# A change to a kernel

A Trainium2 kernel in raw Bass. Each change is traced through the code before it is run; then its result is given, and at the end why.

## The inputs

From the reference program:

~~~python
kernel_name = 'mk_xattn_seq_d1_seqx_r2_0bd140'
~~~

The reference program's inputs, by name, type and shape:

~~~text
x: float32 [16, 512, 512]
ctx_1024: float32 [16, 512, 512]
mask_BxSxS2_ik1: int32 [16, 512, 512]
L0_xattn_Wq: float32 [512, 512]
L0_xattn_bq: float32 [512]
L0_xattn_Wk: float32 [512, 512]
L0_xattn_bk: float32 [512]
L0_xattn_Wv: float32 [512, 512]
L0_xattn_bv: float32 [512]
L0_xattn_Wo: float32 [512, 512]
L0_xattn_bo: float32 [512]
L0_xattn_ln_g: float32 [512]
L0_xattn_ln_b: float32 [512]
~~~

## The kernel

This version passes the check below.

~~~python
from contextlib import ExitStack
import concourse.bass as bass
from concourse import mybir
FP32 = mybir.dt.float32
FP32R = mybir.dt.float32r
BF16 = mybir.dt.bfloat16
INT32 = mybir.dt.int32
ALU = mybir.AluOpType
ACT = mybir.ActivationFunctionType
AX = mybir.AxisListType
NB = 16
L = 512
H = 512
P = 128
NH = 16
D = H // NH
HG = P // D
NG = NH // HG
NC = L // P
NK = H // P
EPS = 1e-5
SCALE = float(D) ** -0.5
MASKED = -1.0e9
BPS = NG * NC
SPS = BPS * HG
STEPS = NB * SPS
LEAD = 3
SEQS_PER_TURN = 2
TURN = SEQS_PER_TURN * SPS
START = -10 * HG
END = STEPS + 6 * HG
FULL = 16
class Plan:
    TILES = {0: ("K", 0, 2), 1: ("O", -1, 0), 2: ("O", -1, 1), 3: ("O", -1, 2), 4: ("O", -1, 3),
             5: ("Q", 0, 2), 6: ("K", 0, 3), 7: ("Q", 0, 3),
             8: ("V", 1, 0), 9: ("V", 1, 1), 10: ("V", 1, 2), 11: ("V", 1, 3),
             12: ("K", 1, 0), 13: ("Q", 1, 0), 14: ("K", 1, 1), 15: ("Q", 1, 1)}
    def __init__(self):
        self.at = {}
        for block in range(START // HG, END // HG):
            kind, seq, n = self.TILES[block % BPS]
            seq += block // BPS
            if 0 <= seq < NB:
                self.at[block] = (kind, seq, n)
    def tile(self, block):
        return self.at.get(block)
    def count(self, kinds, block):
        return sum(1 for b, t in self.at.items() if b <= block and t[0] in kinds)
    def before(self, block):
        return max((b for b in self.at if b < block), default=None)
    def block_of(self, kind, seq, n):
        return next((b for b, t in self.at.items() if t == (kind, seq, n)), None)
PLAN = Plan()
def items_with(step):
    return min(step + 1, STEPS) + (max(0, (step - 3) // SPG) if step >= 3 else 0)
SPG = NC * HG
def items_with_recip(group):
    return items_with((group + 1) * SPG + 2) + 1
def by_vector(step):
    return step % HG == HG - 1
def copies_scalar(step):
    full, rest = divmod(step + 1, HG)
    return full * (HG - 1) + min(rest, HG - 1)
def copies_vector(step):
    return (step + 1) // HG
def xattn_program(nc, x, xT, cT, mask, WqT, WkT, WvT, WoT, bq, bk, bv, bo, ln_g, ln_b, out):
    with ExitStack() as ctx:
        def sb(name, shape, dt=FP32):
            return ctx.enter_context(nc.sbuf_tensor(name, shape, dt))
        def bank(name):
            return ctx.enter_context(nc.psum_tensor(name, [P, L], FP32))
        w_hi = {n: sb(f"w{n}_hi", [P, NK, H], FP32R) for n in "qkv"}
        w_lo = {n: sb(f"w{n}_lo", [P, NK, H], FP32R) for n in "qkv"}
        wo = sb("wo", [P, NK, H])
        c_hi, c_lo = sb("c_hi", [P, NK, L], FP32R), sb("c_lo", [P, NK, L], FP32R)
        x_hi, x_lo = sb("x_hi", [P, NK, L], FP32R), sb("x_lo", [P, NK, L], FP32R)
        raw = sb("raw", [P, NK, L])
        q_hi, q_lo = sb("q_hi", [P, L], FP32R), sb("q_lo", [P, L], FP32R)
        k_hi, k_lo = sb("k_hi", [P, L], FP32R), sb("k_lo", [P, L], FP32R)
        q_stack = sb("q_stack", [P, 2 * HG, L], FP32R)
        k_stack = sb("k_stack", [P, 2 * HG, L], FP32R)
        v = sb("v", [P, 2, NC, H])
        bias = sb("bias", [P, 2, NC, L], BF16)
        probs = sb("probs", [P, 2, L])
        probsT = sb("probsT", [P, 2, NC, HG, P])
        sums = sb("sums", [P, 2, SPG])
        recip = sb("recip", [P, SPG])
        recip_wide = sb("recip_wide", [P, SPG, D])
        recipT = sb("recipT", [P, L])
        ctxT = sb("ctxT", [P, NG, L])
        rows = sb("rows", [P, NC, L])
        negmax = sb("negmax", [P, 8])
        ident = sb("ident", [P, P])
        ident_bf = sb("ident_bf", [P, P], BF16)
        bq_s, bk_s, bv_s = sb("bq_s", [P, NG]), sb("bk_s", [P, NG]), sb("bv_s", [P, NG])
        bo_all = sb("bo_all", [P, H])
        g_all, b_all = sb("g_all", [P, H]), sb("b_all", [P, H])
        stats = sb("stats", [P, 2, 6])
        moments = sb("moments", [P, 2, 2])
        rstd = sb("rstd", [P, 2])
        eps_t, half_t = sb("eps_t", [P, 1]), sb("half_t", [P, 1])
        score_bank = [bank(f"score_bank{n}") for n in range(4)]
        trans_bank = [bank(f"trans_bank{n}") for n in range(2)]
        ctx_bank = bank("ctx_bank")
        proj_bank = bank("proj_bank")
        per_turn = {}
        def sem(name, turn=0):
            s = ctx.enter_context(nc.semaphore(name))
            per_turn[name] = turn
            return s, name
        blocks, groups = TURN // HG, TURN // SPG
        weights_loaded = [sem(f"weights_loaded{n}") for n in range(4)]
        consts_loaded = sem("consts_loaded")
        consts_made = sem("consts_made")
        start_chain = sem("start_chain")
        weights_split = sem("weights_split")
        wo_bv = sem("wo_bv")
        scores_ready = sem("scores_ready", TURN)
        transposed = sem("transposed", TURN + groups)
        ctx_summed = sem("ctx_summed", blocks)
        projected = sem("projected", blocks)
        probs_ready = sem("probs_ready", TURN)
        probsT_scalar = sem("probsT_scalar", TURN - blocks)
        recipT_ready = sem("recipT_ready", groups)
        hi_ready = sem("hi_ready", groups * 2)
        v_ready = sem("v_ready", SEQS_PER_TURN * NC)
        max_ready = sem("max_ready", TURN)
        probsT_vector = sem("probsT_vector", blocks)
        recip_small = sem("recip_small", groups)
        recip_ready = sem("recip_ready", groups)
        ctx_ready = sem("ctx_ready", groups)
        lo_ready = sem("lo_ready", groups * 2)
        row_sum = sem("row_sum", SEQS_PER_TURN * NC)
        row_stats = sem("row_stats", SEQS_PER_TURN * NC)
        stats_seen = sem("stats_seen")
        row_moments = sem("row_moments", SEQS_PER_TURN * NC)
        row_normed = sem("row_normed", SEQS_PER_TURN * NC)
        hi_split = sem("hi_split", SEQS_PER_TURN * NK * 2)
        bias_ready = sem("bias_ready", SEQS_PER_TURN * NC)
        rows_biased = sem("rows_biased", SEQS_PER_TURN * NC)
        eps_added = sem("eps_added", SEQS_PER_TURN * NC)
        rstd_ready = sem("rstd_ready", SEQS_PER_TURN * NC)
        row_scaled = sem("row_scaled", SEQS_PER_TURN * NC)
        row_done = sem("row_done", SEQS_PER_TURN * NC)
        lo_split = sem("lo_split", SEQS_PER_TURN * NK * 2)
        raw_loaded = [sem(f"raw_loaded{n}", SEQS_PER_TURN * 3 * FULL) for n in range(NK)]
        rows_loaded = [sem(f"rows_loaded{n}", SEQS_PER_TURN * FULL) for n in range(NC)]
        rows_stored = [sem(f"rows_stored{n}", SEQS_PER_TURN * FULL) for n in range(NC)]
        STACKED = 3 * HG * FULL
        q_stacked = [sem(f"q_stacked{n}", groups // 2 * STACKED) for n in range(2)]
        k_stacked = [sem(f"k_stacked{n}", groups // 2 * STACKED) for n in range(2)]
        def wait(eng, s, n, turn):
            if n <= 0:
                return
            sem_, name = s
            eng.wait_ge(sem_, n if turn is None else turn * per_turn[name] + n)
        def wait_all(eng, waits, turn):
            if turn is not None:
                waits = [(s, eng.to_reg(turn * per_turn[s[1]] + n)) for s, n in waits]
                turn = None
            for s, n in waits:
                if not isinstance(n, int) or n > 0:
                    eng.wait_ge(s[0], n)
        def walk(eng, body):
            for step in range(START, TURN):
                body(step, None)
            with eng.Fori(0, STEPS // TURN - 2) as turn:
                for step in range(TURN, 2 * TURN):
                    body(step, turn)
            for step in range(STEPS - TURN, END):
                body(step, None)
        def walk_sequences(eng, body):
            for seq in range(-1, SEQS_PER_TURN):
                body(seq, None)
            with eng.Fori(0, STEPS // TURN - 2) as turn:
                for seq in range(SEQS_PER_TURN, 2 * SEQS_PER_TURN):
                    body(seq, turn)
            for seq in range(NB - SEQS_PER_TURN, NB + 1):
                body(seq, None)
        def seq_of(seq, turn):
            return seq if turn is None else turn * SEQS_PER_TURN + seq
        def split_block(which, n, seq):
            first = {"c": 6 * HG + 3, "x": 8 * HG, "mask": 10 * HG}[which]
            return (seq - 1) * SPS + first + n
        block = ctx.enter_context(nc.Block())
        @block.sync
        def _(sp):
            for n, (w, dst) in enumerate(((WvT, v[:, 1]), (WkT, w_stage(probsT)),
                                          (WqT, ctxT[:, :, :]), (WoT, wo[:, :, :]))):
                sp.dma_start(dst, w.rearrange("(t p) n -> p t n", p=P)).then_inc(
                    weights_loaded[n][0], FULL)
            for dst, src in ((bq_s, bq), (bk_s, bk), (bv_s, bv), (bo_all, bo), (g_all, ln_g),
                             (b_all, ln_b)):
                sp.dma_start(dst[:, :], src).then_inc(consts_loaded[0], FULL)
            def load_raw(which, src, seq, turn):
                use = {"c": 0, "x": 1, "mask": 2}[which]
                for t in range(NK):
                    if which == "c":
                        wait(sp, bias_ready, NC * seq - NC + t + 1 if seq else 0, turn)
                    else:
                        wait(sp, lo_split, 2 * NK * seq + (use - 1) * NK + t + 1, turn)
                    dst = raw[:, t] if which != "mask" else raw[:, t].bitcast(INT32)
                    sp.dma_start(dst, src[bass.ds(seq_of(seq, turn), 1), t * P:(t + 1) * P, :]
                                 .rearrange("a p n -> (a p) n")).then_inc(raw_loaded[t][0], FULL)
            def stack(kind, seq, group, turn):
                n = seq * NG + group
                at = PLAN.block_of(kind, seq, group)
                wait_all(sp, ((hi_ready, PLAN.count("QK", at)), (lo_ready, PLAN.count("QK", at)),
                              (scores_ready, (n - 1) * SPG)), turn)
                hi, lo, dst, done = ((q_hi, q_lo, q_stack, q_stacked) if kind == "Q"
                                     else (k_hi, k_lo, k_stack, k_stacked))
                order = (hi, lo, hi) if kind == "Q" else (hi, hi, lo)
                for h in range(HG):
                    for part, src in enumerate(order):
                        sp.dma_start(
                            dst[part * D:(part + 1) * D, (n % 2) * HG + h, :].bitcast(FP32),
                            src[h * D:(h + 1) * D, :].bitcast(FP32)).then_inc(
                            done[n % 2][0], FULL)
            def load_rows(seq, turn):
                for j in range(NC):
                    wait(sp, rows_stored[j], FULL * seq, turn)
                    sp.dma_start(rows[:, j], x[bass.ds(seq_of(seq, turn), 1), j * P:(j + 1) * P, :]
                                 .rearrange("a p n -> (a p) n")).then_inc(rows_loaded[j][0], FULL)
            def store_row(seq, j, turn):
                wait(sp, row_done, seq * NC + j + 1, turn)
                sp.dma_start(out[bass.ds(seq_of(seq, turn), 1), j * P:(j + 1) * P, :]
                             .rearrange("a p n -> (a p) n"), rows[:, j]).then_inc(
                    rows_stored[j][0], FULL)
            def sequence(seq, turn):
                here, before, after = 0 <= seq < NB, seq >= 1, seq + 1 < NB
                if before:
                    load_rows(seq - 1, turn)
                if after:
                    load_raw("c", cT, seq + 1, turn)
                if here:
                    stack("K", seq, 2, turn)
                if before:
                    for j in range(NC - 1):
                        store_row(seq - 1, j, turn)
                if here:
                    stack("Q", seq, 2, turn)
                if before:
                    store_row(seq - 1, NC - 1, turn)
                if here:
                    stack("K", seq, 3, turn)
                if after:
                    load_raw("x", xT, seq + 1, turn)
                if here:
                    stack("Q", seq, 3, turn)
                if after:
                    load_raw("mask", mask, seq + 1, turn)
                    for group in range(2):
                        stack("K", seq + 1, group, turn)
                        stack("Q", seq + 1, group, turn)
            walk_sequences(sp, sequence)
            for j in range(NC):
                sp.wait_ge(rows_stored[j][0], FULL * NB)
        @block.gpsimd
        def _(pool):
            nc.gpsimd.memset(ident[:, :], 0.0).then_inc(consts_made[0], 1)
            nc.gpsimd.memset(eps_t[:, :], EPS).then_inc(consts_made[0], 1)
            nc.gpsimd.memset(half_t[:, :], -0.5).then_inc(consts_made[0], 1)
            pool.wait_ge(consts_made[0], 3)
            nc.gpsimd.affine_select(out=ident[:, :], in_=ident[:, :], compare_op=ALU.not_equal,
                                    fill=1.0, base=0, pattern=[[-1, P]],
                                    channel_multiplier=1).then_inc(consts_made[0], 1)
            pool.wait_ge(consts_made[0], 4)
            nc.gpsimd.tensor_copy(ident_bf[:, :], ident[:, :]).then_inc(consts_made[0], 1)
            pool.wait_ge(start_chain[0], 4)
            def sequence(seq, turn):
                if seq >= 1:
                    for j in range(NC):
                        wait(pool, rows_loaded[j], FULL * seq, turn)
                        nc.gpsimd.tensor_tensor(rows[:, j], rows[:, j], bo_all[:, :],
                                                ALU.add).then_inc(rows_biased[0], 1)
                    for j in range(NC):
                        n = (seq - 1) * NC + j
                        wait(pool, row_moments, n + 1, turn)
                        wait(pool, row_normed, n - 1, turn)
                        nc.gpsimd.tensor_tensor(rstd[:, j % 2:j % 2 + 1], moments[:, j % 2, 1:2],
                                                eps_t[:, :], ALU.add).then_inc(eps_added[0], 1)
                        wait(pool, eps_added, n + 1, turn)
                        nc.gpsimd.tensor_tensor(rstd[:, j % 2:j % 2 + 1], rstd[:, j % 2:j % 2 + 1],
                                                half_t[:, :], ALU.pow).then_inc(rstd_ready[0], 1)
                        wait(pool, row_normed, n + 1, turn)
                        nc.gpsimd.tensor_tensor(rows[:, j], rows[:, j], g_all[:, :],
                                                ALU.mult).then_inc(row_scaled[0], 1)
                        wait(pool, row_scaled, n + 1, turn)
                        nc.gpsimd.tensor_tensor(rows[:, j], rows[:, j], b_all[:, :],
                                                ALU.add).then_inc(row_done[0], 1)
                if seq + 1 < NB:
                    for use, (hi, lo) in enumerate(((c_hi, c_lo), (x_hi, x_lo))):
                        for t in range(NK):
                            n = 2 * NK * (seq + 1) + use * NK + t
                            wait(pool, hi_split, n + 1, turn)
                            nc.gpsimd.tensor_tensor(lo[:, t], raw[:, t], hi[:, t].bitcast(FP32),
                                                    ALU.subtract).then_inc(lo_split[0], 1)
            walk_sequences(pool, sequence)
        @block.scalar
        def _(act):
            def step_(step, turn):
                blk, head = divmod(step, HG)
                tile = PLAN.tile(blk)
                if head == HG - 1 and tile and tile[0] != "O":
                    kind, seq, n = tile
                    wait(act, projected, PLAN.count("QKVO", blk), turn)
                    if kind == "V":
                        wait(act, ctx_summed, (seq - 1) * BPS, turn)
                        nc.scalar.copy(v[:, seq % 2, n], proj_bank[:, :]).then_inc(v_ready[0], 1)
                    else:
                        hi, b_, done = ((q_hi, bq_s, q_stacked) if kind == "Q"
                                        else (k_hi, bk_s, k_stacked))
                        g = seq * NG + n - 1
                        wait(act, done[g % 2], (g // 2 + 1) * STACKED, turn)
                        nc.scalar.activation(hi[:, :], proj_bank[:, :], ACT.Identity,
                                             bias=b_[:, n:n + 1]).then_inc(hi_ready[0], 1)
                s = step + 1
                if 0 <= s < STEPS:
                    wait(act, max_ready, s + 1, turn)
                    wait(act, transposed, items_with(s - 2) if s >= 2 else 0, turn)
                    g, at = divmod(s, SPG)
                    if at == 0:
                        wait(act, recip_small, g - 1, turn)
                    nc.scalar.activation(probs[:, s % 2], score_bank[s % 4][:, :], ACT.Exp,
                                         bias=negmax[:, s % 8:s % 8 + 1],
                                         accum_out=sums[:, g % 2, at:at + 1]).then_inc(
                        probs_ready[0], 1)
                if 0 <= step < STEPS and not by_vector(step):
                    copy_transposed(act, step, turn)
                if step % SPG == 2 and step > SPG and step // SPG <= NB * NG:
                    g = step // SPG - 1
                    wait(act, transposed, items_with_recip(g), turn)
                    wait(act, ctx_ready, g, turn)
                    nc.scalar.copy(recipT[:, :], trans_bank[(items_with_recip(g) - 1) % 2][:, :]
                                   ).then_inc(recipT_ready[0], 1)
            def copy_transposed(eng, step, turn):
                blk, head = divmod(step, HG)
                wait(act, transposed, items_with(step), turn)
                wait(act, ctx_summed, blk - 1, turn)
                nc.scalar.copy(probsT[:, blk % 2, :, head, :],
                               trans_bank[(items_with(step) - 1) % 2][:, :].rearrange(
                                   "p (c q) -> p c q", c=NC)).then_inc(probsT_scalar[0], 1)
            act.wait_ge(start_chain[0], 4)
            walk(act, step_)
        @block.vector
        def _(dve):
            dve.wait_ge(weights_loaded[0][0], FULL)
            split_weight(nc, dve, w_hi["v"], w_lo["v"], v[:, 1], weights_split, 1)
            dve.wait_ge(weights_loaded[1][0], FULL)
            split_weight(nc, dve, w_hi["k"], w_lo["k"], w_stage(probsT), weights_split, 3)
            dve.wait_ge(weights_loaded[2][0], FULL)
            nc.vector.tensor_scalar(ctxT[:, :, :], ctxT[:, :, :], SCALE, None,
                                    ALU.mult).then_inc(start_chain[0], 1)
            dve.wait_ge(consts_loaded[0], 6 * FULL)
            nc.vector.tensor_scalar(bq_s[:, :], bq_s[:, :], SCALE, None,
                                    ALU.mult).then_inc(start_chain[0], 1)
            dve.wait_ge(start_chain[0], 2)
            split_weight(nc, dve, w_hi["q"], w_lo["q"], ctxT[:, :, :], weights_split, 5)
            nc.vector.tensor_copy(recip_wide[:, :, :].rearrange("p (g a) d -> p g (a d)", g=NG),
                                  bv_s[:, :].unsqueeze(2).to_broadcast([P, NG, P])).then_inc(
                start_chain[0], 1)
            dve.wait_ge(wo_bv[0], 1)
            nc.vector.tensor_tensor(bo_all[:, :], proj_bank[:, :], bo_all[:, :],
                                    ALU.add).then_inc(start_chain[0], 1)
            def step_(step, turn):
                blk, head = divmod(step, HG)
                seq = blk // BPS
                tile, last = PLAN.tile(blk), PLAN.tile(blk - 1)
                if step % SPG == 0 and 1 <= step // SPG <= NB * NG:
                    g = step // SPG - 1
                    wait(dve, probs_ready, (g + 1) * SPG, turn)
                    wait(dve, recip_ready, g, turn)
                    nc.vector.reciprocal(recip[:, :], sums[:, g % 2]).then_inc(recip_small[0], 1)
                s = step + 2
                if 0 <= s < STEPS:
                    wait(dve, scores_ready, s + 1, turn)
                    wait(dve, probs_ready, s - 7, turn)
                    nc.vector.tensor_reduce(negmax[:, s % 8:s % 8 + 1], score_bank[s % 4][:, :],
                                            AX.X, ALU.max, negate=True).then_inc(max_ready[0], 1)
                if step % SPG == 0 and 1 <= step // SPG <= NB * NG:
                    wait(dve, recip_small, g + 1, turn)
                    wait(dve, transposed, items_with_recip(g - 1) if g else 0, turn)
                    nc.vector.tensor_copy(recip_wide[:, :, :], recip[:, :].unsqueeze(2)
                                          .to_broadcast([P, SPG, D])).then_inc(recip_ready[0], 1)
                if step % SPG == HG and 1 <= step // SPG <= NB * NG:
                    g = step // SPG - 1
                    wait(dve, ctx_summed, (g + 1) * NC, turn)
                    wait(dve, recipT_ready, g + 1, turn)
                    if g % NG == 0:
                        wait(dve, projected, PLAN.count("QKVO", blk - 1), turn)
                    nc.vector.tensor_tensor(ctxT[:, g % NG], ctx_bank[:, :], recipT[:, :],
                                            ALU.mult).then_inc(ctx_ready[0], 1)
                if head == HG - 1 and tile and tile[0] in "QK":
                    kind, seq_t, n = tile
                    hi, lo, b_, done = ((q_hi, q_lo, bq_s, q_stacked) if kind == "Q"
                                        else (k_hi, k_lo, bk_s, k_stacked))
                    g = seq_t * NG + n - 1
                    wait(dve, hi_ready, PLAN.count("QK", blk), turn)
                    wait(dve, done[g % 2], (g // 2 + 1) * STACKED, turn)
                    nc.vector.scalar_tensor_tensor(
                        out=lo[:, :], in0=proj_bank[:, :], scalar=b_[:, n:n + 1],
                        in1=hi[:, :].bitcast(FP32), op0=ALU.add,
                        op1=ALU.subtract).then_inc(lo_ready[0], 1)
                if head == HG - 1 and tile and tile[0] == "O":
                    n = tile[1] * NC + tile[2]
                    wait(dve, projected, PLAN.count("QKVO", blk), turn)
                    wait(dve, rows_biased, n + 1, turn)
                    nc.vector.tensor_tensor(rows[:, tile[2]], proj_bank[:, :], rows[:, tile[2]],
                                            ALU.add).then_inc(row_sum[0], 1)
                if 0 <= step < STEPS and by_vector(step):
                    wait(dve, transposed, items_with(step), turn)
                    wait(dve, ctx_summed, blk - 1, turn)
                    nc.vector.tensor_copy(probsT[:, blk % 2, :, head, :],
                                          trans_bank[(items_with(step) - 1) % 2][:, :].rearrange(
                                              "p (c q) -> p c q", c=NC)).then_inc(
                        probsT_vector[0], 1)
                if last and last[0] == "O":
                    j = last[2]
                    n = last[1] * NC + j
                    if head == 0:
                        wait(dve, row_sum, n + 1, turn)
                        wait(dve, row_moments, n - 1, turn)
                        nc.vector.bn_stats(stats[:, j % 2], rows[:, j]).then_inc(row_stats[0], 1)
                    if head == 1:
                        wait(dve, row_stats, n + 1, turn)
                        wait(dve, row_normed, n - 1, turn)
                        dve.sem_inc(stats_seen[0], 1)
                        nc.vector.bn_aggr(moments[:, j % 2], stats[:, j % 2]).then_inc(
                            row_moments[0], 1)
                    if head == 3:
                        wait(dve, row_moments, n + 1, turn)
                        wait(dve, rstd_ready, n + 1, turn)
                        nc.vector.tensor_scalar(rows[:, j], rows[:, j], moments[:, j % 2, 0:1],
                                                rstd[:, j % 2:j % 2 + 1], ALU.subtract,
                                                ALU.mult).then_inc(row_normed[0], 1)
                for which, hi in (("c", c_hi), ("x", x_hi), ("mask", None)):
                    for t in range(NK):
                        for to in (seq, seq + 1):
                            if not 0 <= to < NB or split_block(which, t, to) != step:
                                continue
                            use = {"c": 0, "x": 1, "mask": 2}[which]
                            wait(dve, raw_loaded[t], FULL * (3 * to + use + 1), turn)
                            if which == "mask":
                                wait(dve, scores_ready, (to - 1) * SPS, turn)
                                nc.vector.tensor_scalar(
                                    bias[:, to % 2, t], raw[:, t].bitcast(INT32), 0.0, MASKED,
                                    ALU.is_equal, ALU.mult).then_inc(bias_ready[0], 1)
                            else:
                                wait(dve, projected, PLAN.count("QKVO", PLAN.block_of(
                                    "K" if which == "c" else "Q", to - 1, NG - 1)) if to else 0,
                                    turn)
                                nc.vector.tensor_copy(hi[:, t], raw[:, t]).then_inc(
                                    hi_split[0], 1)
            walk(dve, step_)
        @block.tensor
        def _(pe):
            pe.wait_ge(consts_made[0], 5)
            pe.wait_ge(weights_loaded[3][0], FULL)
            pe.wait_ge(start_chain[0], 3)
            for t in range(NK):
                last = nc.tensor.matmul(proj_bank[:, :], recip_wide[:, t * 4:(t + 1) * 4, :]
                                        .rearrange("p a d -> p (a d)"), wo[:, t],
                                        start=t == 0, stop=t == NK - 1)
            last.then_inc(wo_bv[0], 1)
            pe.wait_ge(start_chain[0], 4)
            pe.wait_ge(weights_split[0], 6)
            def bank_is_free(item, turn):
                if item < 3:
                    return
                for s in copied_before[item - 2]:
                    wait(pe, s[0], s[1], turn)
            def scores(s, turn):
                g, at = divmod(s, SPG)
                c, h = divmod(at, HG)
                slot = (g % 2) * HG + h
                wait(pe, probs_ready, s - 3, turn)
                if at == 0:
                    wait(pe, q_stacked[g % 2], (g // 2 + 1) * STACKED, turn)
                    wait(pe, k_stacked[g % 2], (g // 2 + 1) * STACKED, turn)
                    if g % NG == 0:
                        wait(pe, bias_ready, (g // NG + 1) * NC, turn)
                out_ = score_bank[s % 4][:, :]
                nc.tensor.matmul(out_, q_stack[0:3 * D, slot, c * P:(c + 1) * P],
                                 k_stack[0:3 * D, slot, :], start=True, stop=False)
                nc.tensor.matmul(out_, ident_bf[:, :], bias[:, (g // NG) % 2, c], start=False,
                                 stop=True).then_inc(scores_ready[0], 1)
            def projection(blk, head, turn):
                tile = PLAN.tile(blk)
                if not tile or head == HG - 1:
                    return
                kind, seq, n = tile
                if head == 0:
                    b = PLAN.before(blk)
                    if b is not None:
                        k = PLAN.tile(b)[0]
                        s = {"Q": lo_ready, "K": lo_ready, "V": v_ready, "O": row_sum}[k]
                        wait(pe, s, PLAN.count("QK" if k in "QK" else k, b), turn)
                cols = slice(n * P, (n + 1) * P)
                if kind == "O":
                    if head == 0:
                        wait(pe, ctx_ready, (seq + 1) * NG, turn)
                    parts = [(ctxT[:, t, cols], wo[:, t], t) for t in range(NK)]
                    share = ((0, 2), (2, 3), (3, 4))[head]
                else:
                    hi, lo = (x_hi, x_lo) if kind == "Q" else (c_hi, c_lo)
                    wh, wl = w_hi[kind.lower()], w_lo[kind.lower()]
                    parts = []
                    for t in range(NK):
                        a, b_, u, w = ((hi, lo, wh, wl) if kind == "V" else (wh, wl, hi, lo))
                        parts += [(a[:, t, cols], u[:, t], t), (b_[:, t, cols], u[:, t], t),
                                  (a[:, t, cols], w[:, t], t)]
                    share = (4 * head, 4 * head + 4)
                for m in range(*share):
                    a, u, t = parts[m]
                    if kind != "O" and m % 3 == 0:
                        at = 2 * NK * seq + (NK if kind == "Q" else 0) + t + 1
                        if (kind, n) in (("V", 0), ("Q", 0)):
                            wait(pe, lo_split, at, turn)
                    last = nc.tensor.matmul(proj_bank[:, :], a, u, start=m == 0,
                                            stop=m == len(parts) - 1)
                if share[1] == len(parts):
                    last.then_inc(projected[0], 1)
            def transposes(step, turn):
                item = items_with(step)
                wait(pe, probs_ready, step + 1, turn)
                bank_is_free(item, turn)
                for c in range(NC):
                    last = nc.tensor.transpose(trans_bank[(item - 1) % 2][:, c * P:(c + 1) * P],
                                               probs[:, step % 2, c * P:(c + 1) * P], ident[:, :])
                last.then_inc(transposed[0], 1)
            def recip_transposes(g, turn):
                item = items_with_recip(g)
                wait(pe, recip_ready, g + 1, turn)
                bank_is_free(item, turn)
                for c in range(NC):
                    last = nc.tensor.transpose(
                        trans_bank[(item - 1) % 2][:, c * P:(c + 1) * P],
                        recip_wide[:, c * HG:(c + 1) * HG, :].rearrange("p a d -> p (a d)"),
                        ident[:, :])
                last.then_inc(transposed[0], 1)
            def context(blk, kc, turn):
                g, c = divmod(blk, NC)
                if kc == 0:
                    wait(pe, probsT_scalar, copies_scalar(blk * HG + HG - 1), turn)
                    wait(pe, probsT_vector, copies_vector(blk * HG + HG - 1), turn)
                    if c == 0:
                        wait(pe, ctx_ready, g, turn)
                        if g % NG == 0:
                            wait(pe, v_ready, (g // NG + 1) * NC, turn)
                for h in range(HG):
                    col = (g % NG * HG + h) * D
                    last = nc.tensor.matmul(
                        ctx_bank[h * D:(h + 1) * D, c * P:(c + 1) * P],
                        v[:, (g // NG) % 2, kc, col:col + D], probsT[:, blk % 2, kc, h, :],
                        start=kc == 0, stop=kc == NC - 1)
                if kc == NC - 1:
                    last.then_inc(ctx_summed[0], 1)
            copied_before = {}
            for s in range(STEPS):
                copied_before[items_with(s)] = [(probsT_vector, copies_vector(s)) if by_vector(s)
                                                else (probsT_scalar, copies_scalar(s))]
            for g in range(NB * NG):
                copied_before[items_with_recip(g)] = [(recipT_ready, g + 1)]
            def step_(step, turn):
                blk, head = divmod(step, HG)
                if 0 <= step + LEAD < STEPS:
                    scores(step + LEAD, turn)
                projection(blk, head, turn)
                if 0 <= step < STEPS:
                    transposes(step, turn)
                if 1 <= blk <= STEPS // HG:
                    context(blk - 1, head, turn)
                if step % SPG == 2 and step > SPG and step // SPG <= NB * NG:
                    recip_transposes(step // SPG - 1, turn)
            walk(pe, step_)
def w_stage(probsT):
    return probsT[:, :, :, :, :].rearrange("p a c h q -> p (a c h q)")[:, 0:NK * H].rearrange(
        "p (t n) -> p t n", t=NK)
def split_weight(nc, dve, hi, lo, src, done, count):
    nc.vector.tensor_copy(hi[:, :, :], src).then_inc(done[0], 1)
    dve.wait_ge(done[0], count)
    nc.vector.tensor_tensor(lo[:, :, :], src, hi[:, :, :].bitcast(FP32),
                            ALU.subtract).then_inc(done[0], 1)
def kernel(x, ctx_1024, mask_BxSxS2_ik1, L0_xattn_Wq, L0_xattn_bq, L0_xattn_Wk, L0_xattn_bk,
           L0_xattn_Wv, L0_xattn_bv, L0_xattn_Wo, L0_xattn_bo, L0_xattn_ln_g, L0_xattn_ln_b):
    import numpy as np
    import concourse.bacc as bacc
    from concourse.bass_utils import run_bass_kernel_spmd
    def a(t):
        return np.asarray(t)
    def columns(t):
        return np.ascontiguousarray(a(t).reshape(NG, P).T)
    def everywhere(t):
        return np.ascontiguousarray(np.broadcast_to(a(t), (P, H)))
    ins = {
        "x_dram": np.ascontiguousarray(a(x)),
        "xT_dram": np.ascontiguousarray(a(x).transpose(0, 2, 1)),
        "cT_dram": np.ascontiguousarray(a(ctx_1024).transpose(0, 2, 1)),
        "mask_dram": np.ascontiguousarray(a(mask_BxSxS2_ik1)),
        "WqT_dram": np.ascontiguousarray(a(L0_xattn_Wq).T),
        "WkT_dram": np.ascontiguousarray(a(L0_xattn_Wk).T),
        "WvT_dram": np.ascontiguousarray(a(L0_xattn_Wv).T),
        "WoT_dram": np.ascontiguousarray(a(L0_xattn_Wo).T),
        "bq_dram": columns(L0_xattn_bq),
        "bk_dram": columns(L0_xattn_bk),
        "bv_dram": columns(L0_xattn_bv),
        "bo_dram": everywhere(L0_xattn_bo),
        "ln_g_dram": everywhere(L0_xattn_ln_g),
        "ln_b_dram": everywhere(L0_xattn_ln_b),
    }
    nc = bacc.Bacc("TRN2", target_bir_lowering=False, num_devices=1)
    aps = [nc.dram_tensor(n, t.shape, mybir.dt.from_np(t.dtype), kind="ExternalInput").ap()
           for n, t in ins.items()]
    aps.append(nc.dram_tensor("out_dram", (NB, L, H), FP32, kind="ExternalOutput").ap())
    xattn_program(nc, *aps)
    r = run_bass_kernel_spmd(nc, [ins], core_ids=[0])
    return r.results[0]["out_dram"]
~~~

## The check

Each version is built for the chip and then run in the instruction-level simulator with its race detector on. The run must end, and the outputs must be finite and agree with the reference within bounds. A version can fail by a data race, a semaphore race, a deadlock, NaN or inf, wrong values, a read of memory that it has not written, or a refusal by the build. The simulator fills memory that was never written with NaN and refuses most reads of bytes that still belong to an earlier tile.

## Change 1, to the kernel above

~~~diff
--- before.py
+++ after.py
@@ -4,6 +4,7 @@
 FP32 = mybir.dt.float32
 FP32R = mybir.dt.float32r
 BF16 = mybir.dt.bfloat16
+FP8 = mybir.dt.float8e5
 INT32 = mybir.dt.int32
 ALU = mybir.AluOpType
 ACT = mybir.ActivationFunctionType
@@ -20,7 +21,8 @@
 NK = H // P
 EPS = 1e-5
 SCALE = float(D) ** -0.5
-MASKED = -1.0e9
+ROOT = float(2 ** 15)
+MASKED = -ROOT * ROOT
 BPS = NG * NC
 SPS = BPS * HG
 STEPS = NB * SPS
@@ -80,7 +82,7 @@
         q_stack = sb("q_stack", [P, 2 * HG, L], FP32R)
         k_stack = sb("k_stack", [P, 2 * HG, L], FP32R)
         v = sb("v", [P, 2, NC, H])
-        bias = sb("bias", [P, 2, NC, L], BF16)
+        bias = sb("bias", [P, 2, NC, L], FP8)
         probs = sb("probs", [P, 2, L])
         probsT = sb("probsT", [P, 2, NC, HG, P])
         sums = sb("sums", [P, 2, SPG])
@@ -91,7 +93,13 @@
         rows = sb("rows", [P, NC, L])
         negmax = sb("negmax", [P, 8])
         ident = sb("ident", [P, P])
-        ident_bf = sb("ident_bf", [P, P], BF16)
+        ident_root = sb("ident_root", [P, P], BF16)
+        col_sum = recip_wide[0:1, :, :].rearrange("p a d -> p (a d)")
+        col_full = recipT[0:1, :]
+        col_bias = sb("col_bias", [1, L], FP32R)
+        agreed, uniform = sb("agreed", [1, 1]), sb("uniform", [1, 1])
+        differ = sb("differ", [1, 1], INT32)
+        roots = sb("roots", [P, 1], BF16)
         bq_s, bk_s, bv_s = sb("bq_s", [P, NG]), sb("bk_s", [P, NG]), sb("bv_s", [P, NG])
         bo_all = sb("bo_all", [P, H])
         g_all, b_all = sb("g_all", [P, H]), sb("b_all", [P, H])
@@ -99,6 +107,7 @@
         moments = sb("moments", [P, 2, 2])
         rstd = sb("rstd", [P, 2])
         eps_t, half_t = sb("eps_t", [P, 1]), sb("half_t", [P, 1])
+        root_t = sb("root_t", [P, 1])
         score_bank = [bank(f"score_bank{n}") for n in range(4)]
         trans_bank = [bank(f"trans_bank{n}") for n in range(2)]
         ctx_bank = bank("ctx_bank")
@@ -119,6 +128,8 @@
         transposed = sem("transposed", TURN + groups)
         ctx_summed = sem("ctx_summed", blocks)
         projected = sem("projected", blocks)
+        tensor_held = sem("tensor_held")
+        cols_summed = sem("cols_summed", SEQS_PER_TURN)
         probs_ready = sem("probs_ready", TURN)
         probsT_scalar = sem("probsT_scalar", TURN - blocks)
         recipT_ready = sem("recipT_ready", groups)
@@ -132,11 +143,18 @@
         lo_ready = sem("lo_ready", groups * 2)
         row_sum = sem("row_sum", SEQS_PER_TURN * NC)
         row_stats = sem("row_stats", SEQS_PER_TURN * NC)
-        stats_seen = sem("stats_seen")
+        vector_held = sem("vector_held")
         row_moments = sem("row_moments", SEQS_PER_TURN * NC)
         row_normed = sem("row_normed", SEQS_PER_TURN * NC)
         hi_split = sem("hi_split", SEQS_PER_TURN * NK * 2)
         bias_ready = sem("bias_ready", SEQS_PER_TURN * NC)
+        cols_taken = sem("cols_taken", SEQS_PER_TURN)
+        cols_full = sem("cols_full", SEQS_PER_TURN)
+        cols_agree = sem("cols_agree", SEQS_PER_TURN)
+        cols_counted = sem("cols_counted", SEQS_PER_TURN)
+        uniform_ready = sem("uniform_ready", SEQS_PER_TURN)
+        differ_ready = sem("differ_ready", SEQS_PER_TURN)
+        col_bias_ready = sem("col_bias_ready", SEQS_PER_TURN)
         rows_biased = sem("rows_biased", SEQS_PER_TURN * NC)
         eps_added = sem("eps_added", SEQS_PER_TURN * NC)
         rstd_ready = sem("rstd_ready", SEQS_PER_TURN * NC)
@@ -149,6 +167,7 @@
         STACKED = 3 * HG * FULL
         q_stacked = [sem(f"q_stacked{n}", groups // 2 * STACKED) for n in range(2)]
         k_stacked = [sem(f"k_stacked{n}", groups // 2 * STACKED) for n in range(2)]
+        bias_stacked = [sem(f"bias_stacked{n}", groups // 2 * HG * FULL) for n in range(2)]
         def wait(eng, s, n, turn):
             if n <= 0:
                 return
@@ -216,6 +235,12 @@
                             dst[part * D:(part + 1) * D, (n % 2) * HG + h, :].bitcast(FP32),
                             src[h * D:(h + 1) * D, :].bitcast(FP32)).then_inc(
                             done[n % 2][0], FULL)
+                if kind == "K":
+                    wait(sp, col_bias_ready, seq + 1, turn)
+                    for h in range(HG):
+                        sp.dma_start(k_stack[3 * D:3 * D + 1, (n % 2) * HG + h, :].bitcast(FP32),
+                                     col_bias[:, :].bitcast(FP32)).then_inc(
+                            bias_stacked[n % 2][0], FULL)
             def load_rows(seq, turn):
                 for j in range(NC):
                     wait(sp, rows_stored[j], FULL * seq, turn)
@@ -265,7 +290,14 @@
                                     fill=1.0, base=0, pattern=[[-1, P]],
                                     channel_multiplier=1).then_inc(consts_made[0], 1)
             pool.wait_ge(consts_made[0], 4)
-            nc.gpsimd.tensor_copy(ident_bf[:, :], ident[:, :]).then_inc(consts_made[0], 1)
+            nc.gpsimd.memset(root_t[:, :], ROOT).then_inc(consts_made[0], 1)
+            pool.wait_ge(consts_made[0], 5)
+            nc.gpsimd.tensor_tensor(ident_root[:, :], ident[:, :], root_t[:, :].to_broadcast([P, P]),
+                                    ALU.mult).then_inc(consts_made[0], 1)
+            nc.gpsimd.memset(roots[:, :], ROOT).then_inc(consts_made[0], 1)
+            pool.wait_ge(consts_made[0], 7)
+            nc.gpsimd.memset(q_stack[3 * D:3 * D + 1, :, :].bitcast(FP32), 1.0).then_inc(
+                consts_made[0], 1)
             pool.wait_ge(start_chain[0], 4)
             def sequence(seq, turn):
                 if seq >= 1:
@@ -331,6 +363,8 @@
                     g = step // SPG - 1
                     wait(act, transposed, items_with_recip(g), turn)
                     wait(act, ctx_ready, g, turn)
+                    if g % NG == 2 and g // NG + 1 < NB:
+                        wait(act, col_bias_ready, g // NG + 2, turn)
                     nc.scalar.copy(recipT[:, :], trans_bank[(items_with_recip(g) - 1) % 2][:, :]
                                    ).then_inc(recipT_ready[0], 1)
             def copy_transposed(eng, step, turn):
@@ -424,7 +458,7 @@
                     if head == 1:
                         wait(dve, row_stats, n + 1, turn)
                         wait(dve, row_normed, n - 1, turn)
-                        dve.sem_inc(stats_seen[0], 1)
+                        dve.sem_inc(vector_held[0], 1)
                         nc.vector.bn_aggr(moments[:, j % 2], stats[:, j % 2]).then_inc(
                             row_moments[0], 1)
                     if head == 3:
@@ -433,6 +467,8 @@
                         nc.vector.tensor_scalar(rows[:, j], rows[:, j], moments[:, j % 2, 0:1],
                                                 rstd[:, j % 2:j % 2 + 1], ALU.subtract,
                                                 ALU.mult).then_inc(row_normed[0], 1)
+                if blk % BPS == 11 and head == HG - 1 and 0 <= seq + 1 < NB:
+                    mask_columns(seq + 1, turn)
                 for which, hi in (("c", c_hi), ("x", x_hi), ("mask", None)):
                     for t in range(NK):
                         for to in (seq, seq + 1):
@@ -442,19 +478,49 @@
                             wait(dve, raw_loaded[t], FULL * (3 * to + use + 1), turn)
                             if which == "mask":
                                 wait(dve, scores_ready, (to - 1) * SPS, turn)
+                                dve.sem_inc(vector_held[0], 1)
                                 nc.vector.tensor_scalar(
-                                    bias[:, to % 2, t], raw[:, t].bitcast(INT32), 0.0, MASKED,
-                                    ALU.is_equal, ALU.mult).then_inc(bias_ready[0], 1)
+                                    bias[:, to % 2, t], raw[:, t].bitcast(INT32), 0.0, -ROOT,
+                                    ALU.is_equal, ALU.mult, saturate=False).then_inc(bias_ready[0], 1)
                             else:
                                 wait(dve, projected, PLAN.count("QKVO", PLAN.block_of(
                                     "K" if which == "c" else "Q", to - 1, NG - 1)) if to else 0,
                                     turn)
                                 nc.vector.tensor_copy(hi[:, t], raw[:, t]).then_inc(
                                     hi_split[0], 1)
+            def mask_columns(to, turn):
+                wait(dve, cols_summed, to + 1, turn)
+                if to:
+                    wait(dve, transposed, items_with_recip((to - 1) * NG + 1), turn)
+                nc.vector.tensor_copy(col_sum, proj_bank[0:1, :]).then_inc(cols_taken[0], 1)
+                wait(dve, cols_taken, to + 1, turn)
+                wait(dve, ctx_ready, (to - 1) * NG + 2 if to else 0, turn)
+                nc.vector.tensor_scalar(col_full, col_sum, L * MASKED, None,
+                                        ALU.is_equal).then_inc(cols_full[0], 1)
+                wait(dve, cols_full, to + 1, turn)
+                nc.vector.scalar_tensor_tensor(out=col_sum, in0=col_sum, scalar=0.0,
+                                               in1=col_full, op0=ALU.is_equal,
+                                               op1=ALU.add).then_inc(cols_agree[0], 1)
+                wait(dve, cols_agree, to + 1, turn)
+                nc.vector.tensor_reduce(agreed[:, :], col_sum, AX.X,
+                                        ALU.add).then_inc(cols_counted[0], 1)
+                wait(dve, cols_counted, to + 1, turn)
+                nc.vector.tensor_scalar(uniform[:, :], agreed[:, :], float(L), None,
+                                        ALU.is_equal).then_inc(uniform_ready[0], 1)
+                wait(dve, scores_ready, (to - 1) * SPS + 1 if to else 0, turn)
+                nc.vector.tensor_scalar(differ[:, :], agreed[:, :], float(L), None,
+                                        ALU.is_lt).then_inc(differ_ready[0], 1)
+                wait(dve, uniform_ready, to + 1, turn)
+                if to:
+                    g = to * NG - 1
+                    wait(dve, bias_stacked[g % 2], (g // 2 + 1) * HG * FULL, turn)
+                nc.vector.tensor_scalar(col_bias[:, :], col_full, uniform[:, :], MASKED,
+                                        ALU.mult, ALU.mult).then_inc(col_bias_ready[0], 1)
             walk(dve, step_)
         @block.tensor
         def _(pe):
-            pe.wait_ge(consts_made[0], 5)
+            masks_differ = pe.alloc_register("masks_differ")
+            pe.wait_ge(consts_made[0], 8)
             pe.wait_ge(weights_loaded[3][0], FULL)
             pe.wait_ge(start_chain[0], 3)
             for t in range(NK):
@@ -473,17 +539,34 @@
                 g, at = divmod(s, SPG)
                 c, h = divmod(at, HG)
                 slot = (g % 2) * HG + h
-                wait(pe, probs_ready, s - 3, turn)
                 if at == 0:
                     wait(pe, q_stacked[g % 2], (g // 2 + 1) * STACKED, turn)
                     wait(pe, k_stacked[g % 2], (g // 2 + 1) * STACKED, turn)
+                    wait(pe, bias_stacked[g % 2], (g // 2 + 1) * HG * FULL, turn)
                     if g % NG == 0:
-                        wait(pe, bias_ready, (g // NG + 1) * NC, turn)
+                        wait(pe, differ_ready, g // NG + 1, turn)
+                        pe.sem_inc(tensor_held[0], 1)
+                        pe.reg_load(masks_differ, differ[0:1, 0:1])
                 out_ = score_bank[s % 4][:, :]
-                nc.tensor.matmul(out_, q_stack[0:3 * D, slot, c * P:(c + 1) * P],
-                                 k_stack[0:3 * D, slot, :], start=True, stop=False)
-                nc.tensor.matmul(out_, ident_bf[:, :], bias[:, (g // NG) % 2, c], start=False,
-                                 stop=True).then_inc(scores_ready[0], 1)
+                rows_ = 3 * D + 1
+                q_, k_ = q_stack[0:rows_, slot, c * P:(c + 1) * P], k_stack[0:rows_, slot, :]
+                with pe.If_ne(masks_differ, 0):
+                    wait(pe, probs_ready, s - 3, turn)
+                    nc.tensor.matmul(out_, q_, k_, start=True, stop=False)
+                    nc.tensor.matmul(out_, ident_root[:, :], bias[:, (g // NG) % 2, c], start=False,
+                                     stop=True).then_inc(scores_ready[0], 1)
+                with pe.Else():
+                    wait(pe, probs_ready, s - 3, turn)
+                    nc.tensor.matmul(out_, q_, k_, start=True, stop=True).then_inc(
+                        scores_ready[0], 1)
+            def sum_columns(to, turn):
+                wait(pe, v_ready, (to + 1) * NC, turn)
+                wait(pe, bias_ready, (to + 1) * NC, turn)
+                pe.sem_inc(tensor_held[0], 1)
+                for c in range(NC):
+                    last = nc.tensor.matmul(proj_bank[0:1, :], roots[:, :], bias[:, to % 2, c],
+                                            start=c == 0, stop=c == NC - 1)
+                last.then_inc(cols_summed[0], 1)
             def projection(blk, head, turn):
                 tile = PLAN.tile(blk)
                 if not tile or head == HG - 1:
@@ -491,7 +574,9 @@
                 kind, seq, n = tile
                 if head == 0:
                     b = PLAN.before(blk)
-                    if b is not None:
+                    if blk % BPS == 12:
+                        wait(pe, cols_taken, seq + 1, turn)
+                    elif b is not None:
                         k = PLAN.tile(b)[0]
                         s = {"Q": lo_ready, "K": lo_ready, "V": v_ready, "O": row_sum}[k]
                         wait(pe, s, PLAN.count("QK" if k in "QK" else k, b), turn)
@@ -566,6 +651,8 @@
                 if 0 <= step + LEAD < STEPS:
                     scores(step + LEAD, turn)
                 projection(blk, head, turn)
+                if blk % BPS == 11 and head == HG - 1 and 0 <= blk // BPS + 1 < NB:
+                    sum_columns(blk // BPS + 1, turn)
                 if 0 <= step < STEPS:
                     transposes(step, turn)
                 if 1 <= blk <= STEPS // HG:
~~~

### Trace

1. Hunks in order.
- Constants: adds `FP8`; `ROOT` = 2^15, `MASKED` = -2^30.
- `bias` becomes FP8, 8192 to 4096 bytes per partition.
- New buffers `ident_root`, `col_bias` (2048 bytes), `agreed`, `uniform`, `differ`, `roots`, `root_t`. `col_sum` aliases row 0 of `recip_wide`, `col_full` row 0 of `recipT`.
- New semaphores: `tensor_held`, `cols_summed`, `cols_taken`, `cols_full`, `cols_agree`, `cols_counted`, `uniform_ready`, `differ_ready`, `col_bias_ready`, `bias_stacked`; `stats_seen` is renamed `vector_held`.
- SP: four DMAs of `col_bias` into `k_stack` row 96 per K stack.
- Pool: constants, and ones in `q_stack` row 96.
- ACT: a wait before some `recipT` copies.
- DVE: FP8 mask write; `mask_columns` at block 11, head 3.
- PE: `reg_load`, If/Else in `scores`, `sum_columns` into `proj_bank`, changed wait for block 12.

2. Arithmetic. HG=4, NG=NC=NK=4, SPG=16, BPS=16, SPS=64, TURN=128, STEPS=1024. -2^15 is a power of two inside e5m2's range, so FP8 holds it exactly, as bf16 does for `ROOT`. A masked entry contributes -2^30. A column sum over 512 masked rows is -2^39, exactly `L * MASKED`. Partial sums are multiples of 2^30, at most 512 of them, exact in fp32. An unmasked column gives 0 or -0.0, and `is_equal` with 0.0 accepts both. So `agreed` is 512 exactly when every column is all masked or all open. A mixed column gives less, `uniform`=0, `differ`=1.

3. Both branches. Differ=0: row 96 of the 97-row matmul adds 1.0 * (-2^30) on masked columns. Differ=1: `col_bias` is a zero and the second matmul adds the mask. Each branch has one start, one stop and one `scores_ready` increment. Could the changed magnitude harm a fully masked row? At 2^30 the fp32 spacing is 64 or more, as near 1e9, so small scores vanish in both versions.

4. Constants on Pool. Increments: three memsets, affine_select 4, `root_t` 5, then `wait_ge(...,5)`, `ident_root` 6, `roots` 7, wait 7, the `q_stack` memset 8. PE waits for 8. Row 96 is outside the stacking DMAs' rows 0..95, so nothing overwrites the ones. Partition 96 starts a quadrant.

5. `proj_bank`. For `to`=0, step -17 is block -5, and -5 mod 16 = 11 with seq -1. The V tile is finished by PE at head 2 and copied by ACT at the start of head 3. `wait(pe, v_ready, (to + 1) * NC)` is 4, so the bank is free. `bias_ready` 4 comes from DVE steps -24..-21. DVE reads after `cols_summed`. At block 12 PE waits `cols_taken, seq + 1`; that tile is `("K", 1, 0)`, whose seq equals `to`, so the count is `to`+1. The dropped `v_ready` wait is covered inside `sum_columns`. The collision rule in the Trainium skill's PSUM page (two engines, same bank and quadrant) is met by these waits.

6. Could step 11/3 deadlock? PE waits for V from ACT; ACT's preceding work needs transposes that PE issued at earlier steps. DVE's vector copy waits for transposes(step), which PE issues after `sum_columns`, and DVE owes it only earlier `bias_ready`. Then DVE takes the sum and PE's block 12 proceeds. PE's scores just before block 12's projection need `probs_ready` 48 for s=51 (sequence-relative), made at ACT's step 46, whose maximum DVE made earlier. No cycle.

7. `recip_wide` alias. For `to`=1, `mask_columns` runs at step 47. The last full write was at step 32 for g=1, transposed by PE at step 34. The wait is `items_with_recip((to - 1) * NG + 1)`, g=1: matching. The next write at step 48 rewrites all of it after DVE waited `cols_counted`, which covers the last read of `col_sum`. For `to`=0, the opening bv matmul finished before `wait_ge(wo_bv[0], 1)`.

8. `recipT` alias. The g=1 copy at step 34 is read at step 36; `ctx_ready` 2 is what DVE waits for. ACT's next write is g=2 at step 50, which now waits `col_bias_ready, g // NG + 2` = 2, that is `to`=1 done. For g=62, 15+1 is not below 16 and no `mask_columns` exists, so the skip is right. For `to`=0, ACT's g=0 copy is behind scores, which are behind `bias_stacked` and so `col_bias_ready` 1.

9. `col_bias` overwrite. At `to`=1 it waits `bias_stacked[1]` for g=3, count (1+1)*64=128: groups 1 and 3. Are group 2's reads, on `bias_stacked[0]`, ordered? DVE at step 47 already waited `scores_ready` 50; PE's scores for s=32 waited `bias_stacked[0]` at 128. Closed, transitively. The Trainium skill's DMA page warns that two DMAs in flight on one semaphore may fill each other's count. Group n+2's DMAs follow `scores_ready, (n - 1) * SPG` for their own n, hence PE's wait on the full earlier count. No intermediate value within a group is waited for.

10. `differ` and the register. DVE writes `differ` for `to` after `scores_ready` at (to-1)*64+1; PE's `reg_load` for `to`-1 precedes that first score in its stream. PE loads after `differ_ready` `to`+1. First load is at s=0, before any branch. In the loop, steps 128.. give s=131.., using the value loaded at s=128 in the prologue; the next loads are at s=192 and s=256. `agreed` and `uniform` rewrites follow the previous sequence's readers through PE's scores and DVE's waits.

11. FP8 `bias` slot `to%2`. It was last read by scores of `to`-2 and by `sum_columns(to-2)`. `scores_ready, (to - 1) * SPS` covers both, the latter being earlier in PE order.

12. Turn counts. `col_bias_ready` etc. are 2 per turn. `bias_stacked` is 4 groups * 4 DMAs * 16 = 256 = `groups // 2 * HG * FULL`. `to` is 0,1,2 in the prologue, 3..14 in the loop, 15 in the epilogue.

13. SP order. `stack("K", seq + 1, 0)` issues its copies, then waits `col_bias_ready`, made at block 11 before block 12's K tile. K group 2 and 3 waits find the count met. The DMA into row 96 reuses a slot only after scores of group n-2.

14. Legality. One-partition DVE inputs both start at partition 0, and only `proj_bank` is a PSUM input. All 97 rows fit the array. Mixed bf16 stationary and FP8 moving operands, `saturate=False` and a PE `reg_load` from SBUF are builder matters on which the Trainium skill does not say; nothing printed contradicts them. `probs_ready` stays before the first matmul in both branches. Space shrinks by about 2 KiB.

15. Forecast: a pass. The riskiest access is the single `col_bias` overwritten while group 2's DMAs might read; `scores_ready` at step 47 closes it, and ACT's new wait closes the `recipT` alias. Remaining doubt lies in the operand types and the branch and register handling.

Verdict before the run: it passes the check (chance of passing: 77 in 100).

### Result

The version passed the check.

## Why change 1 passed

A near version failed with a data race:

~~~text
RaceCondition: Serialization hazard (Pool instruction with Q7 core 6 writing SBUF partitions 96-111 then Pool instruction with Q7 core 0 writing SBUF partitions 96-111): the earlier instruction is Pool instruction #12 and engine Pool is only synchronized with Pool instructions through #10 when the current instruction issues; two Q7 cores both reading, or both writing, the same 16 SBUF partitions at the same time can corrupt data and hang the Pool engine (seen on trn2 hardware). Make the Pool engine wait for the earlier instruction's completion before it issues the current one.
Earlier instruction:
[cut]
~~~

From that version to this one (the hunks that bear on the fault; 6 others are left out):

~~~diff
--- before.py
+++ after.py
@@ -295,4 +296,5 @@
                                     ALU.mult).then_inc(consts_made[0], 1)
             nc.gpsimd.memset(roots[:, :], ROOT).then_inc(consts_made[0], 1)
+            pool.wait_ge(consts_made[0], 7)
             nc.gpsimd.memset(q_stack[3 * D:3 * D + 1, :, :].bitcast(FP32), 1.0).then_inc(
                 consts_made[0], 1)
~~~

The place where it could most easily have broken is Pool's setup. `memset(roots[:, :], ROOT)` starts at partition 0, so core 6 writes partitions 96-111. `memset(q_stack[3 * D:3 * D + 1, :, :]...)` starts at partition 96. Cores are counted from the operand's start partition, so there core 0 serves 96-111. The buffers differ, but two cores write the same 16 partitions.

The message states the deciding rule: Pool must wait for the earlier instruction's completion before it issues the current one. The GPSIMD page adds that consecutive Pool instructions are not a barrier between the cores.

`pool.wait_ge(consts_made[0], 7)` does this. Three memsets, `affine_select`, `root_t`, `ident_root` and `roots` make exactly seven increments, so both full-height writes after the wait for 5 are finished.

The near version lacks that wait. Its message names #12 (core 6) as the earlier instruction, with Pool synchronized only through #10. The pair is likely the `roots` memset and the row-96 memset. The six other differing hunks are not printed, so they are not judged here; the added wait is the completion wait for which the message asks.

The aliases hold separately. ACT's `col_bias_ready, g // NG + 2` protects `recipT`. DVE's wait on `transposed` protects `recip_wide`.

The trace in hindsight. The forecast was right. Step 4 lists "wait 7" and counts its increments correctly, but it never asks which Q7 core serves partition 96, so the nearest fault was passed over. Noting "Partition 96 starts a quadrant" does not close it. Steps 5 to 11 do close the `proj_bank`, alias, `differ` and `bias` risks with correct counts. Step 14 rested on a guess about mixed bf16 and FP8 matmul operands, `saturate=False` and `reg_load`. The result settles that the build and the simulator accept them, and settles nothing about the chip.

To carry over. When a new Pool instruction starts at a partition other than 0, map its Q7 cores from that start and check for a completion wait after earlier Pool instructions whose different cores touch the same 16 partitions, even in other buffers.
